# Expert-weight preparation split into w1 and w2 halves, with the residual input loaded and biased one batch earlier

A Trainium2 kernel in raw Bass, reviewed for correctness before it was run.

## The reference

~~~python
import numpy as np
import jax
import jax.numpy as jnp
def _softmax(x, axis=-1):
    return jax.nn.softmax(x, axis=axis)
def _gelu(x):
    return jax.nn.gelu(x, approximate=True)
def _silu(x):
    return jax.nn.silu(x)
def _sigmoid(x):
    return jax.nn.sigmoid(x)
def _layernorm(x, axis=-1, eps=1e-05):
    m = jnp.mean(x, axis=axis, keepdims=True)
    v = jnp.var(x, axis=axis, keepdims=True)
    return (x - m) / jnp.sqrt(v + eps)
def _scatter_add(tgt, idx, src, axis=0):
    return tgt.at[idx].add(src)
def _segment_sum(src, seg, n):
    return jax.ops.segment_sum(src, seg, n)
kernel_name = 'mk_xattn_ffn_d1_seqx_r4_4d04ca'
def setup_inputs(seed: int=0):
    np.random.seed(seed)
    _w = jnp.asarray
    def _rec_inputs():
        import jax
        import jax.numpy as jnp
        _rk = jax.random.key(seed)
        x = -0.0002928 + 1 * jax.random.normal(jax.random.fold_in(_rk, 1), (8, 512, 256), jnp.float32)
        _lenS = 512 - jax.random.randint(jax.random.fold_in(_rk, 7), (8,), 0, max(1, 512 // 4) + 1, jnp.int32)
        _lenS2 = 512 - jax.random.randint(jax.random.fold_in(_rk, 8), (8,), 0, max(1, 512 // 4) + 1, jnp.int32)
        _ctx_1024P = jax.random.normal(jax.random.fold_in(_rk, 11), (8, 16, 256), jnp.float32)
        _ctx_1024c = jax.random.dirichlet(jax.random.fold_in(_rk, 511), 0.3 * jnp.ones((16,), jnp.float32), (8, 512))
        _ctx_1024t = jnp.einsum('bsk,bkd->bsd', _ctx_1024c, _ctx_1024P)
        _ctx_1024t = _ctx_1024t * jax.lax.rsqrt(jnp.mean(jnp.square(_ctx_1024t)) + 1e-12) * 0.953939
        ctx_1024 = -1.39393e-06 + 0.999914 * (_ctx_1024t + 0.3 * jax.random.normal(jax.random.fold_in(_rk, 611), (8, 512, 256), jnp.float32))
        return (x, ctx_1024)
    x, ctx_1024 = _rec_inputs()
    def _L0_xattn_setup():
        import jax, jax.numpy as jnp
        import numpy as np
        B, T, D, H = (2, 512, 256, 16)
        DH = D // H
        key = jax.random.key(seed)
        ks = jax.random.split(key, 11)
        s = 1.0 / np.sqrt(D)
        return {'q': jax.random.normal(ks[0], (B, T, D), jnp.float32), 'k': jax.random.normal(ks[1], (B, T, D), jnp.float32), 'v': jax.random.normal(ks[2], (B, T, D), jnp.float32), 'wq_w': jax.random.normal(ks[3], (D, D), jnp.float32) * s, 'wq_b': jnp.zeros((D,), jnp.float32), 'wk_w': jax.random.normal(ks[4], (D, D), jnp.float32) * s, 'wk_b': jnp.zeros((D,), jnp.float32), 'wv_w': jax.random.normal(ks[5], (D, D), jnp.float32) * s, 'wv_b': jnp.zeros((D,), jnp.float32), 'wo_w': jax.random.normal(ks[6], (D, D), jnp.float32) * s, 'wo_b': jnp.zeros((D,), jnp.float32)}
    _L0_xattn_all = _L0_xattn_setup()
    _L0_xattn_in = {k: v for k, v in _L0_xattn_all.items() if k in ('wq_w', 'wq_b', 'wk_w', 'wk_b', 'wv_w', 'wv_b', 'wo_w', 'wo_b')}
    del _L0_xattn_all
    def _L0_ffn_setup():
        import jax, jax.numpy as jnp
        import numpy as np
        B, S, D, H, E = (2, 512, 256, 1024, 8)
        key = jax.random.key(seed)
        k0, k1, k2, k3 = jax.random.split(key, 4)
        x = jax.random.normal(k0, (B, S, D), dtype=jnp.float32)
        router_w = jax.random.normal(k1, (E, D), dtype=jnp.float32) * 0.02
        w1 = jax.random.normal(k2, (E, D, H), dtype=jnp.float32) * 0.02
        w2 = jax.random.normal(k3, (E, H, D), dtype=jnp.float32) * 0.02
        return {'x': x, 'router_w': router_w, 'w1': w1, 'w2': w2}
    _L0_ffn_all = _L0_ffn_setup()
    _L0_ffn_in = {k: v for k, v in _L0_ffn_all.items() if k in ('router_w', 'w1', 'w2')}
    del _L0_ffn_all
    return {'x': x, 'ctx_1024': ctx_1024, 'L0_xattn_wq_w': _L0_xattn_in['wq_w'], 'L0_xattn_wq_b': _L0_xattn_in['wq_b'], 'L0_xattn_wk_w': _L0_xattn_in['wk_w'], 'L0_xattn_wk_b': _L0_xattn_in['wk_b'], 'L0_xattn_wv_w': _L0_xattn_in['wv_w'], 'L0_xattn_wv_b': _L0_xattn_in['wv_b'], 'L0_xattn_wo_w': _L0_xattn_in['wo_w'], 'L0_xattn_wo_b': _L0_xattn_in['wo_b'], 'L0_ffn_router_w': _L0_ffn_in['router_w'], 'L0_ffn_w1': _L0_ffn_in['w1'], 'L0_ffn_w2': _L0_ffn_in['w2']}
def reference(x, ctx_1024, L0_xattn_wq_w, L0_xattn_wq_b, L0_xattn_wk_w, L0_xattn_wk_b, L0_xattn_wv_w, L0_xattn_wv_b, L0_xattn_wo_w, L0_xattn_wo_b, L0_ffn_router_w, L0_ffn_w1, L0_ffn_w2):
    import jax
    import jax.numpy as jnp
    def _L0_xattn_ref(q, k, v, wq_w, wq_b, wk_w, wk_b, wv_w, wv_b, wo_w, wo_b):
        import jax, jax.numpy as jnp
        import numpy as np
        B, T, D, H = (2, 512, 256, 16)
        DH = D // H
        b, t, d = q.shape
        wq = (q @ wq_w.T + wq_b).reshape(b, t, H, DH)
        wk = (k @ wk_w.T + wk_b).reshape(b, t, H, DH)
        wv = (v @ wv_w.T + wv_b).reshape(b, t, H, DH)
        scores = jnp.einsum('bthd,bshd->bhts', wq, wk) / jnp.sqrt(jnp.float32(DH))
        probs = jax.nn.softmax(scores, axis=-1)
        attn = jnp.einsum('bhts,bshd->bthd', probs, wv)
        attn = attn.reshape(b, t, d)
        return attn @ wo_w.T + wo_b
    def _L0_ffn_ref(x, router_w, w1, w2):
        import jax, jax.numpy as jnp
        import numpy as np
        B, S, D, H, E = (2, 512, 256, 1024, 8)
        b, s, d = x.shape
        e = router_w.shape[0]
        xf = x.reshape(-1, d)
        probs = jax.nn.softmax(xf @ router_w.T, axis=-1)
        topv, topi = jax.lax.top_k(probs, 2)
        topv = topv / (topv.sum(axis=-1, keepdims=True) + 1e-09)
        cw = (jax.nn.one_hot(topi, e, dtype=xf.dtype) * topv[..., None]).sum(axis=1)
        h = jax.nn.gelu(jnp.einsum('td,edh->teh', xf, w1), approximate=False)
        y = jnp.einsum('teh,ehd->ted', h, w2)
        out = jnp.einsum('te,ted->td', cw, y)
        return out.reshape(b, s, d)
    x = x + _L0_xattn_ref(_layernorm(x, axis=-1), ctx_1024, ctx_1024, L0_xattn_wq_w, L0_xattn_wq_b, L0_xattn_wk_w, L0_xattn_wk_b, L0_xattn_wv_w, L0_xattn_wv_b, L0_xattn_wo_w, L0_xattn_wo_b)
    x = x + _L0_ffn_ref(_layernorm(x, axis=-1), L0_ffn_router_w, L0_ffn_w1, L0_ffn_w2)
    return x
_drawn_inputs = setup_inputs
def setup_inputs(seed=0):
    import zlib
    import numpy as np
    out = dict(_drawn_inputs(seed))
    spreads = {'L0_xattn_wq_b': (0.0, 0.397),
     'L0_xattn_wk_b': (0.0, 0.8),
     'L0_xattn_wv_b': (0.0, 0.1),
     'L0_xattn_wo_b': (0.0, 0.1)}
    factors = {}
    for name, (base, spread) in spreads.items():
        noise = np.random.default_rng([zlib.crc32(name.encode()), seed]).standard_normal(out[name].shape)
        drawn = base * np.exp(spread * noise) if base else spread * noise
        out[name] = jnp.asarray(drawn.astype(out[name].dtype))
    for name, factor in factors.items():
        out[name] = (out[name] * factor).astype(out[name].dtype)
    return out
~~~

## The kernel before

This version passed the check below.

Parts that the change does not touch are left out, as marked.

~~~python
from contextlib import ExitStack
import concourse.bass as bass
from concourse import mybir
F32 = mybir.dt.float32
F16 = mybir.dt.float16
BF16 = mybir.dt.bfloat16
I32 = mybir.dt.int32
U32 = mybir.dt.uint32
ALU = mybir.AluOpType
ACT = mybir.ActivationFunctionType
AX = mybir.AxisListType
P = 128
B, T, D = 8, 512, 256
NH, DH = 16, 16
KC = D // P
TT = T // P
E, HID = 8, 1024
HC = HID // P
N = B * T
REGION = N + P
XW = D
W_CW, W_ID, ROWW = XW, XW + E, XW + E + 1
WSC = 256.0
PARTS = 3
RUNS = ((0, 48, 0, 3), (48, 32, 0, 2), (80, 16, 0, 1))
KRUNS = ((0, 48, 0, 3), (48, 32, 1, 3), (80, 16, 2, 3))
ORDER = (2, 3, 0, 1)
KS, KM = 96, 98
QK_STEPS = (1, 3, 6, 7)
HIGH_STEPS = (4, 5, 6, 7, 8, 10, 11, 13)
STEPS = 16
LEAD = 6
EPS = 1e-5
MAXT = 2 * N // P + E
TN = MAXT + 3
def build(nc, x, ctxT, wqT, wkT, wvT, woT, bq, bk, bv, bo, rwT, w1, w2, out):
    scr = [nc.dram_tensor(f"scr_{n}", [B, NH, PARTS, DH, T], BF16).ap() for n in "qk"]
    wsp = nc.dram_tensor("wsp", [E, P, 8 * HID], F16).ap()
    rows_d = nc.dram_tensor("rows_d", [E * REGION, ROWW], F32).ap()
    with ExitStack() as ctx:
        def sb(name, shape, dt=F32):
            return ctx.enter_context(nc.sbuf_tensor(name, shape, dt))
        def ps(name, shape, dt=F32):
            return ctx.enter_context(nc.psum_tensor(name, shape, dt))
        def sem(name):
            return ctx.enter_context(nc.semaphore(name))
# ... lines 47 to 53 left out
        pad_row = sb("pad_row", [P, ROWW])
        wq = sb("wq", [P, KC, D])
        wk = sb("wk", [P, KC, D])
        wv = sb("wv", [P, KC, D])
        wo = sb("wo", [P, KC, D])
        rw = sb("rw", [P, KC, E])
        bqk = sb("bqk", [P, 4])
        bvb = sb("bvb", [P, D])
        bob = sb("bob", [P, D])
        xt = sb("xt", [P, TT, D])
        xr = sb("xr", [P, TT, D])
        ct = sb("ct", [P, KC, T])
        xn = sb("xn", [P, TT, D])
        xnT = sb("xnT", [P, KC, T])
        parts = sb("parts", [P, 4, PARTS, T], BF16)
        rest = sb("rest", [P, 2, T])
# ... lines 70 to 75 left out
        attn = sb("attn", [P, TT, D])
        attnT = sb("attnT", [P, KC, T])
        x1 = sb("x1", [P, TT, D])
        xn2 = sb("xn2", [P, TT, D])
        xn2T = sb("xn2T", [P, KC, T])
        row = sb("row", [P, TT, ROWW])
        row16 = row[:, :, 0:XW].bitcast(F16)
# ... lines 83 to 101 left out
        tab = sb("tab_tiles", [P, 2, E + 1], I32)
        wst = sb("wst", [P, 4 * HID])
        wsh = sb("wsh", [P, 8 * HID], F16)
        whl = [sb(f"whl{q}", [P, 8 * HID], F16) for q in range(2)]
        hf = xt[:].rearrange("p a b -> p (a b)")
        hh = xnT[:].rearrange("p a b -> p (a b)").bitcast(F16)[:, 0:HID]
        hl = xnT[:].rearrange("p a b -> p (a b)").bitcast(F16)[:, HID:2 * HID]
        xrow = sb("xrow", [P, XW])
        xrow2 = xn[:, 0]
        xrow16 = xrow2.bitcast(F16)
        xT = sb("xT", [P, 4 * P], F16)
        meta_cw = sb("meta_cw", [P, 1])
        meta_in = sb("meta_in", [P, 1], U32)
        meta_id = sb("meta_id", [P, 1], U32)
        iota_t = sb("iota_t", [P, TN])
        tt_f = wst[:, 0:2 * TN * (E - 1)].rearrange("p (a t e) -> p a t e", a=2, e=E - 1)
        tt_s = wst[:, 2 * HID:2 * HID + 7 * TN].rearrange("p (a t) -> p a t", a=7)
        tile_tab = sb("tile_tab", [P, 2, TN], I32)
        ys = pvs[:, 0:D]
        A = ps("A", [P, 2, T])
        Bp = ps("Bp", [P, 2, T])
        PV = ps("PV", [P, T])
        M = [ps(f"M{m}", [P, T]) for m in range(3)]
        names = """consts cin cin_k cin_q c_exp x_in xr_in ct_in bn ag lnv_s y0 nw xn_s xnT_ps xnT_sb qk_ps p1 r_s p2 p3
            v_ps v_sb vaug_s a_done red b_done exp pv pve pvt rec_s attn_g attnT_ps attnT_sb o_ps x1_s xb x1_st
            bn2 ag2 lnv2 y02 nw2 xn2_s xh xl xn2T_ps xn2T_sb lgT_ps lgT_sb lg_ps rtc ex mask_s cw_s rank_ps slot
            idw sct maxT neg fin fin2 tabs padd w_in w_s w_h w_l wst_s wprep xrow_in xrow_s t_ps xT_s s1 gelu hh_s hl_s s2 y_s
            meta scat outinit ponce wgt plc passed""".split()
        S = {k: sem("s_" + k) for k in names}
        st_part = [sem(f"s_st{i}") for i in range(4)]
        qk_in = [sem(f"s_qk{g}") for g in range(4)]
        mrow = [sem(f"s_mrow{g}") for g in range(4)]
        wld = [sem(f"s_wld{q}") for q in range(2)]
        def wait(eng, s, value):
            eng.wait_ge(s, value)
            if not isinstance(value, int):
                eng.sem_inc(S["passed"], 1)
        A4 = M[1][:].rearrange("p (q j r) -> p q j r", q=TT, j=4)
        XT16 = M[1][:].bitcast(F16)[:, 0:4 * P]
        def rows_of(m):
            return M[m][:].rearrange("p (a n) -> p a n", a=2)
        block = ctx.enter_context(nc.Block())
        @block.sync
        def _(sp):
            def load_w(w, src, sem_):
                sp.dma_start(w[:], src.rearrange("(c p) n -> p c n", p=P)).then_inc(sem_, 16)
            def load_x(b):
                sp.dma_start(xt[:], x[bass.ds(b, 1)].rearrange("a (t p) d -> p (a t) d", p=P)).then_inc(S["x_in"], 16)
            def load_ct(b):
                sp.dma_start(ct[:], ctxT[bass.ds(b, 1)].rearrange("a (c p) t -> p (a c) t", p=P)).then_inc(S["ct_in"], 16)
            def store_parts(n, i):
                dst, h = scr[i // 2], i % 2
                for c in range(PARTS):
                    wait(sp, (S["p1"], S["p2"], S["p3"])[c], 4 * n + ORDER.index(i) + 1)
                    at = c if i < 2 else PARTS - 1 - c
                    sp.dma_start(dst[bass.ds(n, 1), 8 * h:8 * h + 8, at].rearrange("a h d t -> (a h) d t"),
                                 parts[:, i, c, :]).then_inc(st_part[i], 16)
            def load_stack(n, g, first):
                for i in (g // 2, 2 + g // 2):
                    wait(sp, st_part[i], 48 * (n + 1))
                if not first:
                    wait(sp, S["b_done"], 64 * (n - 1) + 16 * (g + 1))
                for st, src, runs in ((qst, scr[0], RUNS), (kst, scr[1], KRUNS)):
                    for r0, nr, c0, c1 in runs:
                        sp.dma_start(st[r0:r0 + nr, g],
                                     src[bass.ds(n, 1), 4 * g:4 * g + 4, c0:c1].rearrange("a h c d t -> (c d) (a h) t")
                                     ).then_inc(qk_in[g], 16)
            def store_x1(t):
                wait(sp, S["x1_s"], 2 * t + 2)
                sp.dma_start(out[bass.ds(t * T, T)].rearrange("(t p) d -> p t d", p=P), x1[:]).then_inc(S["x1_st"], 16)
            def load_xr(t, first):
                if not first:
                    wait(sp, S["x1_s"], 2 * t)
                sp.dma_start(xr[:], x[bass.ds(t, 1)].rearrange("a (t p) d -> p (a t) d", p=P)).then_inc(S["xr_in"], 16)
            def prep(e, first):
                if not first:
                    wait(sp, S["w_l"], 2 * e)
                sp.dma_start(wst[:, 0:2 * HID].rearrange("p (c n) -> p c n", c=KC),
                             w1[bass.ds(e, 1)].rearrange("a (c p) n -> p (a c) n", p=P)).then_inc(S["w_in"], 16)
                sp.dma_start(wst[:, 2 * HID:4 * HID].rearrange("p (c n) -> p c n", c=HC),
                             w2[bass.ds(e, 1)].rearrange("a (c p) n -> p (a c) n", p=P)).then_inc(S["w_in"], 16)
            def prep_out(e):
                wait(sp, S["w_l"], 2 * e + 2)
                sp.dma_start(wsp[bass.ds(e, 1)].rearrange("a p n -> p (a n)"), wsh[:]).then_inc(S["wprep"], 16)
            load_w(wk, wkT, S["cin_k"])
            load_ct(0)
            for i, bias in enumerate((bk, bq)):
                sp.dma_start(bqk[:, 2 - 2 * i:4 - 2 * i], bias.rearrange("(h p) -> p h", p=P),
                             allow_slow_non_contiguous=True).then_inc(S["cin_k"], 16)
            load_w(wv, wvT, S["cin"])
            for t_, bias in ((bvb, bv), (bob, bo)):
                sp.dma_start(t_[:], bias.rearrange("(a n) -> a n", a=1).to_broadcast([P, D])).then_inc(S["cin"], 16)
            load_w(wo, woT, S["cin"])
            load_w(rw, rwT, S["cin"])
            for i in ORDER[:3]:
                store_parts(0, i)
            load_stack(0, 0, True)
            store_parts(0, ORDER[3])
            wait(sp, S["xn_s"], TT)
            load_x(1)
            wait(sp, S["v_ps"], 2)
            load_ct(1)
            for g in range(1, 4):
                load_stack(0, g, True)
            def batch(b, first, last):
                n, t = b + 1, b - 1
                if not first:
                    load_xr(t, first=(isinstance(b, int) and b == 1))
                    load_stack(b, 3, False)
                prep(b, first)
                if not last:
                    for i in ORDER[:2]:
                        store_parts(n, i)
                    wait(sp, S["xn_s"], TT * (n + 1))
                    load_x((b + 2) % B)
                if not first:
                    store_x1(t)
                if last:
                    load_xr(b, False)
                if not last:
                    store_parts(n, ORDER[2])
                    load_stack(n, 0, False)
                    store_parts(n, ORDER[3])
                    load_stack(n, 1, False)
                    load_stack(n, 2, False)
                    wait(sp, S["v_ps"], 2 * (n + 1))
                    load_ct((b + 2) % B)
                prep_out(b)
            batch(0, True, False)
            batch(1, False, False)
            with sp.Fori(2, B - 1) as b:
                batch(b, False, False)
            batch(B - 1, False, True)
            store_x1(B - 1)
            wait(sp, S["tabs"], 1)
            for e in range(E):
                c = sp.value_load(tab[0:1, 1, e:e + 1], min_val=0, max_val=N)
                sp.dma_start(rows_d[bass.ds(c + e * REGION, P)], pad_row[:]).then_inc(S["padd"], 16)
            wait(sp, S["tabs"], 2)
            def row_at(i):
                return sp.value_load(tile_tab[0:1, 0, bass.ds(i, 1)], min_val=0, max_val=E * REGION - P)
            def load_row(i, at):
                if not isinstance(i, int) or i:
                    wait(sp, S["xrow_s"], i)
                sp.dma_start(xrow[:], rows_d[bass.ds(at, P), 0:XW]).then_inc(S["xrow_in"], 16)
            def load_meta(i):
                at = row_at(i)
                e = sp.value_load(tile_tab[0:1, 1, bass.ds(i, 1)], min_val=0, max_val=E - 1)
                wait(sp, S["y_s"], 2 * i + 2)
                sp.dma_start(meta_cw[:], rows_d[bass.ds(at, P), bass.ds(e + W_CW, 1)],
                             allow_slow_non_contiguous=True).then_inc(S["meta"], 16)
                sp.dma_start(meta_in[:], rows_d[bass.ds(at, P), W_ID:W_ID + 1].bitcast(U32),
                             allow_slow_non_contiguous=True).then_inc(S["meta"], 16)
            at0, at1, at2 = (row_at(i) for i in range(3))
            last = sp.value_load(tab[0:1, 0, E:E + 1], min_val=8, max_val=MAXT)
            wait(sp, S["padd"], 16 * E)
            wait(sp, S["sct"], 16 * 2 * TT * B)
            load_row(0, at0)
            load_row(1, at1)
            load_row(2, at2)
            with sp.Fori(0, last) as i:
                load_row(i + 3, row_at(i + 3))
                load_meta(i)
            wait(sp, S["xrow_in"], last * 16 + 48)
            wait(sp, S["scat"], last * 16 + 16)
        @block.gpsimd
        def _(pool):
# ... lines 269 to 304 left out
            def values(n, g, first):
                wait(pool, S["v_sb"], 2 * n + 2)
                if not first:
                    wait(pool, S["pv"], 16 * (n - 1) + 4 * (g + 1))
                c = slice(4 * DH * g, 4 * DH * g + 4 * DH)
                nc.gpsimd.tensor_tensor(vaug[:, g, :, :, 0:DH], vn[:, :, c].rearrange("p t (h d) -> p t h d", h=4),
                                        bvb[:, c].rearrange("p (a h d) -> p a h d", a=1, h=4)
                                        .to_broadcast([P, TT, 4, DH]), ALU.add).then_inc(S["vaug_s"], 1)
            def expert_low(e, k):
                wait(pool, S["w_h"], 16 * e + 8 * k + 8)
                a, hi, lo = wst[:, 2 * HID * k:2 * HID * k + 2 * HID], 4 * HID * k, 4 * HID * k + 2 * HID
                nc.gpsimd.tensor_tensor(wsh[:, lo:lo + 2 * HID], a, wsh[:, hi:hi + 2 * HID],
                                        ALU.subtract).then_inc(S["w_l"], 1)
            def residual(t):
                wait(pool, S["xr_in"], 16 * (t + 1))
                nc.gpsimd.tensor_tensor(xr[:], xr[:], bob[:].rearrange("p (a d) -> p a d", a=1).to_broadcast([P, TT, D]),
                                        ALU.add).then_inc(S["xb"], 1)
            def rows(t, first):
                wait(pool, S["xn2_s"], TT * (t + 1))
                if not first:
                    wait(pool, S["sct"], 128 * t)
                nc.gpsimd.tensor_copy(row16[:, :, 0:D], xn2[:]).then_inc(S["xh"], 1)
                wait(pool, S["xh"], t + 1)
                nc.gpsimd.tensor_tensor(row16[:, :, D:2 * D], xn2[:], row16[:, :, 0:D], ALU.subtract).then_inc(S["xl"], 1)
                nc.gpsimd.tensor_copy(row[:, :, W_ID].bitcast(I32), tok_id[:, bass.ds(t * TT, TT)]).then_inc(S["idw"], 1)
            def scatter(t):
                wait(pool, S["slot"], t + 1)
                wait(pool, S["cw_s"], t + 1)
                wait(pool, S["xl"], t + 1)
                wait(pool, S["idw"], t + 1)
                for c in range(2):
                    for tt in range(TT):
                        pool.indirect_dma_start(
                            rows_d, bass.IndirectOffsetOnAxis(slots_u[:, c * TT + tt:c * TT + tt + 1], axis=0),
                            row[:, tt, :], None).then_inc(S["sct"], 16)
            for i in ORDER:
                split(0, i, True)
            wait(pool, S["cin"], 16 * 5)
            for g in range(4):
                values(0, g, True)
            def batch(b, first, last):
                n, t = b + 1, b - 1
                if not first:
                    values(b, 3, False)
                    residual(t)
                if not last:
                    for i in ORDER:
                        split(n, i, False)
                if not first:
                    wait(pool, S["wprep"], 16 * b)
                expert_low(b, 0)
                if not first:
                    rows(t, first=(isinstance(b, int) and b == 1))
                expert_low(b, 1)
                if not last:
                    for g in range(3):
                        values(n, g, False)
                if last:
                    residual(b)
                if not first:
                    scatter(t)
            batch(0, True, False)
            batch(1, False, False)
            with pool.Fori(2, B - 1) as b:
                batch(b, False, False)
            batch(B - 1, False, True)
            def load_weights(e, q):
                pool.dma_start(whl[q][:], wsp[bass.ds(e, 1)].rearrange("a p n -> p (a n)")).then_inc(wld[q], 16)
            load_weights(0, 0)
            load_weights(1, 1)
            rows(B - 1, False)
            scatter(B - 1)
            wait(pool, S["wprep"], 16 * E)
            wait(pool, S["tabs"], 1)
            wait(pool, S["x1_st"], 16 * B)
            def expert(e, q, first, last=False):
                lo = pool.value_load(tab[0:1, 0, bass.ds(e, 1)], min_val=0, max_val=MAXT - 1)
                hi = pool.value_load(tab[0:1, 0, bass.ds(e + 1, 1)], min_val=1, max_val=MAXT)
                if not first and not last:
                    wait(pool, S["s2"], lo)
                    load_weights(e + 1, 1 - q)
                with pool.Fori(lo, hi) as i:
                    wait(pool, S["y_s"], 2 * i + 4)
                    pool.indirect_dma_start(out, bass.IndirectOffsetOnAxis(meta_id[:, 0:1], axis=0), ys, None,
                                            compute_op=ALU.add).then_inc(S["scat"], 16)
            expert(0, 0, True)
            expert(1, 1, False)
            with pool.Fori(1, E // 2 - 1) as pair:
                expert(2 * pair, 0, False)
                expert(2 * pair + 1, 1, False)
            expert(E - 2, 0, False)
            expert(E - 1, 1, False, True)
        @block.scalar
        def _(act):
            def copy(dst, src):
                return nc.scalar.activation(dst, src, ACT.Copy)
            act.dma_start(xt[:], x[0:1].rearrange("a (t p) d -> p (a t) d", p=P)).then_inc(S["x_in"], 16)
            act.dma_start(wq[:], wqT.rearrange("(c p) n -> p c n", p=P)).then_inc(S["cin_q"], 16)
# ... lines 403 to 434 left out
                if not first and c == 0:
                    act.wait_ge(S["o_ps"], 2 * t)
                copy(attnT[:, c], M[1][:]).then_inc(S["attnT_sb"], 1)
            def xn2T_copy(t, c, first):
                act.wait_ge(S["xn2T_ps"], 2 * t + c + 1)
                if not first and c == 0:
                    act.wait_ge(S["lgT_ps"], t)
                copy(xn2T[:, c], M[1][:]).then_inc(S["xn2T_sb"], 1)
            def lgT_copy(t, first):
                act.wait_ge(S["lgT_ps"], t + 1)
                if not first:
                    act.wait_ge(S["lg_ps"], t)
                copy(lgT[:], M[2][0:E, :]).then_inc(S["lgT_sb"], 1)
            def router_exp(t, first):
                act.wait_ge(S["rtc"], RT * t + 3)
                if not first:
                    act.wait_ge(S["cw_s"], t)
                nc.scalar.activation(rt[:, 1], rt[:, 0], ACT.Exp).then_inc(S["ex"], 1)
            def max_rows(G, g):
                act.wait_ge(S["neg"], 2 * G + 2)
                for c in range(2):
                    act.dma_start(qst[KS + c:KS + c + 1, g].rearrange("a h t -> a (h t)"),
                                  mneg[:, c, :]).then_inc(mrow[g], 16)
            def expert_high(e, c, first):
                if c == 0:
                    act.wait_ge(S["w_in"], 32 * (e + 1))
                    if not first:
                        act.wait_ge(S["wprep"], 16 * e)
                at = T * c + (2 * HID if c >= 4 else 0)
                a = wst[:, T * c:T * c + T]
                nc.scalar.activation(a, a, ACT.Copy, scale=WSC).then_inc(S["w_h"], 1)
                act.wait_ge(S["w_h"], 16 * e + 2 * c + 1)
                copy(wsh[:, at:at + T], a).then_inc(S["w_h"], 1)
            def batch(b, first, last):
                n, t = b + 1, b - 1
                second = isinstance(b, int) and b == 1
                def middle(s):
                    if s == 2 and not last:
                        rstd(n, 0)
                    if s == 3 and not first:
                        attnT_copy(t, 0, second)
                    if s in (4, 5) and not last:
                        xnT_copy(n, s - 4, False)
                    if s == 9 and not first:
                        xn2T_copy(t, 0, second)
                    if s == 10 and not first:
                        lgT_copy(t, second)
                def end(s):
                    if s in QK_STEPS and not last:
                        part1(n, ORDER[QK_STEPS.index(s)], False)
                    if s == 3 and not first:
                        attnT_copy(t, 1, second)
# ... lines 487 to 512 left out
            part1(0, 3, True, 0)
            for c in range(KC):
                xnT_copy(0, c, True)
            act.wait_ge(S["consts"], 1)
# ... lines 517 to 536 left out
            act.wait_ge(S["xnT_ps"], 2 * B)
            nc.scalar.activation(warm[:], eps_t[:, 0:1], ACT.Gelu).then_inc(S["gelu"], 2)
            act.wait_ge(S["tabs"], 1)
            last = act.value_load(tab[0:1, 0, E:E + 1], min_val=8, max_val=MAXT)
            def row_copy(i):
                act.wait_ge(S["xrow_in"], 16 * i + 16)
                if not isinstance(i, int) or i:
                    act.wait_ge(S["t_ps"], i)
                copy(xrow2, xrow[:]).then_inc(S["xrow_s"], 1)
            row_copy(0)
            row_copy(1)
            with act.Fori(0, last) as i:
                for k in range(2):
                    act.wait_ge(S["s1"], 2 * i + k + 1)
                    act.wait_ge(S["hl_s"], 2 * i + k + 1)
                    nc.scalar.activation(hf[:, T * k:T * k + T], A[:, k, :], ACT.Gelu,
                                         scale=1.0 / WSC).then_inc(S["gelu"], 1)
                row_copy(i + 2)
        @block.vector
        def _(dve):
            v = nc.vector
            def stats_of(src, n, k, tt, wait):
                if wait is not None:
                    dve.wait_ge(*wait)
                v.bn_stats(stats[:, k, tt], src[:, tt]).then_inc(S[("bn", "bn2")[k]], 1)
            def aggregate(n, k):
                for tt in range(TT):
                    wait(dve, S[("bn", "bn2")[k]], TT * n + tt + 1)
                    v.bn_aggr(mv[:, k, tt], stats[:, k, tt]).then_inc(S[("ag", "ag2")[k]], 1)
            def newton(n, k, step):
# ... lines 567 to 577 left out
                if step == 3:
                    v.tensor_tensor(r, y, c_, ALU.mult).then_inc(nw, 1)
            def normalise(dst, src, n, k, wait, tiles=range(TT)):
                dve.wait_ge(S[("nw", "nw2")[k]], 4 * n + 4)
                if wait is not None:
                    dve.wait_ge(*wait)
                for tt in tiles:
                    v.tensor_scalar(dst[:, tt], src[:, tt], mv[:, k, tt, 0:1], nt[:, k, 4, tt:tt + 1],
                                    ALU.subtract, ALU.mult).then_inc(S[("xn_s", "xn2_s")[k]], 1)
            def part_rest(n, i, first, m=2):
# ... lines 588 to 597 left out
            def negate(G):
                dve.wait_ge(S["maxT"], G + 1)
                v.tensor_scalar(mneg[:, 0, :], M[0][0:16, 0:P], -1.0, None, ALU.mult).then_inc(S["neg"], 1)
                dve.wait_ge(S["neg"], 2 * G + 1)
                v.scalar_tensor_tensor(mneg[:, 1, :], M[0][0:16, 0:P], -1.0, mneg[:, 0, :], ALU.mult,
                                       ALU.subtract).then_inc(S["neg"], 1)
            def attend(G, g, b, first):
                dve.wait_ge(S["pvt"], G + 1)
# ... lines 606 to 655 left out
            def weigh(t, step, first):
# ... lines 657 to 681 left out
                if step == 11:
                    if not first:
                        dve.wait_ge(S["sct"], 128 * t)
                    v.tensor_tensor(row[:, :, W_CW:W_CW + E], rt[:, 11], rt[:, 12], ALU.add).then_inc(S["cw_s"], 1)
                    return
                i_.then_inc(S["wgt"], 1)
            def place(t, step, first):
                if not (first and step == 0):
                    dve.wait_ge(S["plc"], (PT - 1) * t + min(step, PT - 2))
                C = M[0][:, 0:TT * E].rearrange("p (t e) -> p t e", e=E)
# ... lines 692 to 704 left out
                if step == 6:
                    if not first:
                        dve.wait_ge(S["sct"], 128 * t)
                    v.tensor_copy(slots_u[:], slots[:]).then_inc(S["slot"], 1)
                    return
# ... lines 710 to 712 left out
            def batch(b, first, last):
                n, t = b + 1, b - 1
                second = isinstance(b, int) and b == 1
                def middle(s):
                    if s % 4 == 2 and not (last and s == 14):
# ... lines 718 to 805 left out
            def link(i_):
                nonlocal kf
                kf += 1
                i_.then_inc(S["fin"], 1)
                dve.wait_ge(S["fin"], kf)
            dve.wait_ge(S["plc"], (PT - 1) * B)
            link(v.tensor_copy(cnt_i[:, 0], base[:, 1]))
# ... lines 813 to 819 left out
            link(v.tensor_copy(tab[:, 0, 1:E + 1], cnt_f[:, 2]))
            v.tensor_copy(tab[:, 1, 0:E], cnt_i[:, 0]).then_inc(S["tabs"], 1)
            def over_tiles(a):
                return a.rearrange("p (a e) -> p a e", a=1).to_broadcast([P, TN, E - 1])
            dve.wait_ge(S["w_l"], 2 * E)
            link(v.tensor_tensor(tt_f[:, 0], iota_t[:].rearrange("p (t a) -> p t a", a=1)
                                 .to_broadcast([P, TN, E - 1]), over_tiles(cnt_f[:, 2, 0:E - 1]), ALU.is_ge))
# ... lines 827 to 834 left out
            link(v.tensor_copy(tile_tab[:, 0], tt_s[:, 6]))
            v.tensor_copy(tile_tab[:, 1], tt_s[:, 0]).then_inc(S["tabs"], 1)
            dve.wait_ge(S["qk_ps"], 4 * B)
            v.memset(xT[:], 0.0).then_inc(S["xT_s"], 1)
            v.memset(hh, 0.0).then_inc(S["hh_s"], 2)
            v.memset(hl, 0.0).then_inc(S["hl_s"], 2)
            v.memset(ys, 0.0).then_inc(S["y_s"], 2)
            dve.wait_ge(S["xT_s"], 1)
            dve.wait_ge(S["hh_s"], 2)
            dve.wait_ge(S["hl_s"], 2)
            dve.wait_ge(S["tabs"], 1)
            last = dve.value_load(tab[0:1, 0, E:E + 1], min_val=8, max_val=MAXT)
            def xT_copy(i):
                dve.wait_ge(S["t_ps"], i + 1)
                v.tensor_copy(xT[:], XT16).then_inc(S["xT_s"], 1)
            def h_split(i, wait_s2):
                for k in range(2):
                    c = slice(T * k, T * k + T)
                    dve.wait_ge(S["gelu"], 2 * i + k + 3)
                    if wait_s2:
                        dve.wait_ge(S["s2"], i)
                    v.tensor_copy(hh[:, c], hf[:, c]).then_inc(S["hh_s"], 1)
                    dve.wait_ge(S["hh_s"], 2 * i + k + 3)
                    v.tensor_tensor(hl[:, c], hf[:, c], hh[:, c], ALU.subtract).then_inc(S["hl_s"], 1)
            def y_scale(i):
                dve.wait_ge(S["s2"], i + 1)
                dve.wait_ge(S["meta"], 32 * i + 32)
                dve.wait_ge(S["scat"], 16 * i + 16)
                v.tensor_copy(meta_id[:], meta_in[:]).then_inc(S["y_s"], 1)
                v.tensor_scalar(ys, PV[:, 0:D], meta_cw[:, 0:1], 1.0 / WSC, ALU.mult,
                                ALU.mult).then_inc(S["y_s"], 1)
            xT_copy(0)
            xT_copy(1)
# ... lines 868 to 874 left out
        def _(pe):
# ... lines 876 to 883 left out
            def qk_piece(n, i, after, m=2):
# ... lines 885 to 888 left out
                else:
                    pe.wait_ge(S["xnT_sb"], 2 * n + 2)
                w, src = ((wq, xnT), (wk, ct))[i // 2]
                h = i % 2
                for c in range(KC):
                    i_ = mm(M[m][:], w[:, c, P * h:P * h + P], src[:, c, :], start=(c == 0), stop=(c == KC - 1))
                i_.then_inc(S["qk_ps"], 1)
            def v_piece(n, h, after, m=2):
                pe.wait_ge(*after)
                for q in range(2):
                    t_ = 2 * h + q
                    for c in range(KC):
                        i_ = mm(rows_of(m)[:, q], ct[:, c, P * t_:P * t_ + P], wv[:, c, :], start=(c == 0), stop=(c == KC - 1))
                i_.then_inc(S["v_ps"], 1)
            def max_piece(G, par, after):
                pe.wait_ge(*after)
                pe.wait_ge(S["red"], 16 * G + 16)
                tr(M[0][0:16, 0:P], mx[:, par].rearrange("p h t -> p (h t)"), ident[:]).then_inc(S["maxT"], 1)
            def pvt_piece(G, after):
                pe.wait_ge(*after)
# ... lines 909 to 918 left out
            def o_piece(t, h, after):
                pe.wait_ge(*after)
                pe.wait_ge(S["attnT_sb"], 2 * t + 2)
                for q in range(2):
                    t_ = 2 * h + q
                    for c in range(KC):
                        i_ = mm(rows_of(2)[:, q], attnT[:, c, P * t_:P * t_ + P], wo[:, c, :], start=(c == 0), stop=(c == KC - 1))
                i_.then_inc(S["o_ps"], 1)
            def xn2T_piece(t, c, after):
# ... lines 928 to 932 left out
            def lgT_piece(t, after):
                pe.wait_ge(*after)
                pe.wait_ge(S["xn2T_sb"], 2 * t + 2)
                for c in range(KC):
                    i_ = mm(M[2][0:E, :], rw[:, c, :], xn2T[:, c, :], start=(c == 0), stop=(c == KC - 1))
                i_.then_inc(S["lgT_ps"], 1)
            def lg_piece(t, after):
# ... lines 940 to 956 left out
            def score_a(b, h, j):
                g = (h // 4) % 4
                if j == 0 and h % 4 == 0:
                    pe.wait_ge(qk_in[g], 96 * (b + 1 + h // 16))
                if not (isinstance(b, int) and b == 0 and h == 0 and j < 2):
                    pe.wait_ge(S["red"], (16 * b + h) * 4 + j - 1)
                mm(A[:, j % 2, :], qst[0:KS, g, h % 4, P * j:P * j + P], kst[0:KS, g, h % 4, :],
# ... lines 964 to 983 left out
            def batch(b, first, last):
                n, t = b + 1, b - 1
                second = isinstance(b, int) and b == 1
                def middle(s):
                    if s % 4 == 2 and not (last and s == 14):
                        G = 4 * b + s // 4 + 1
                        after = (S["neg"], 2 * G)
                        if s == 2 and not (first or second):
                            after = (S["slot"], b - 1)
# ... lines 993 to 1013 left out
                def end(s):
# ... lines 1015 to 1027 left out
                    if s == 10 and not first:
                        lg_piece(t, (S["neg"], 2 * (4 * b + 3) + 2))
                    if s == 14 and not last:
                        v_piece(n, 0, (S["r_s"], 4 * n + 4) if first else (S["lgT_sb"], t + 1))
                    if s == 14 and not first:
                        rank_piece(t, None if last else (S["neg"], 2 * (4 * b + 4) + 2))
                    if s == 15 and not last:
                        v_piece(n, 1, (S["v_sb"], 2 * n + 1))
# ... lines 1036 to 1079 left out
            def turn(i):
                pe.wait_ge(S["xrow_s"], i + 1)
                pe.wait_ge(S["xT_s"], i + 1)
                for c in range(4):
                    i_ = tr(XT16[:, P * c:P * c + P], xrow16[:, P * c:P * c + P], ident16[:])
                i_.then_inc(S["t_ps"], 1)
            def up(i, q):
                pe.wait_ge(S["xT_s"], i + 2)
                for k in range(2):
                    pe.wait_ge(S["gelu"], 2 * i + k + 1)
                    for m in range(4):
                        hc = 4 * k + m
                        terms = [(wp, c, xp) for c in range(KC) for wp, xp in ((0, 0), (0, 1), (1, 0))]
                        for z, (wp, c, xp) in enumerate(terms):
                            i_ = mm(A[:, k, P * m:P * m + P],
                                    whl[q][:, (2 * wp + c) * HID + P * hc:(2 * wp + c) * HID + P * hc + P],
                                    xT[:, (2 * xp + c) * P:(2 * xp + c) * P + P], start=(z == 0), stop=(z == 5))
                    i_.then_inc(S["s1"], 1)
            def down(i, q):
                pe.wait_ge(S["y_s"], 2 * i + 2)
                for k in range(2):
                    pe.wait_ge(S["hl_s"], 2 * i + k + 3)
                    for m in range(4):
                        hc = 4 * k + m
                        for z, (hp, wp) in enumerate(((hh, 0), (hh, 1), (hl, 0))):
                            at = (4 + 2 * wp) * HID + D * hc
                            i_ = mm(PV[:, 0:D], hp[:, P * hc:P * hc + P], whl[q][:, at:at + D],
                                    start=(hc == 0 and z == 0), stop=(hc == HC - 1 and z == 2))
                i_.then_inc(S["s2"], 1)
            pe.wait_ge(S["tabs"], 1)
            pe.wait_ge(S["pve"], 4 * B)
            pe.wait_ge(S["xn2T_sb"], 2 * B)
# ... lines 1112 to 1136 left out
RT = 15
WT = 12
PT = 8
ROUTE_AT = {(11, 0): (1, 2), (11, 1): (2, 3), (11, 2): (3, 4), (11, 3): (4, 5), (12, 0): (5, 7), (12, 1): (7, 8),
            (12, 2): (8, 10), (12, 3): (10, 11), (13, 0): (11, 12), (13, 1): (12, 13), (13, 2): (13, 15)}
WEIGH_AT = {(13, 3): (0, 1), (14, 0): (1, 3), (14, 1): (3, 4), (14, 2): (4, 6), (14, 3): (6, 8), (15, 0): (8, 10),
            (15, 1): (10, 12)}
PLACE_AT = {(15, 2): (0, 2), (15, 3): (2, 4)}
_INS = ["x", "ctxT", "wqT", "wkT", "wvT", "woT", "bq", "bk", "bv", "bo", "rwT", "w1", "w2"]
def kernel(x, ctx_1024, L0_xattn_wq_w, L0_xattn_wq_b, L0_xattn_wk_w, L0_xattn_wk_b, L0_xattn_wv_w, L0_xattn_wv_b,
# ... lines 1147 to 1159 left out
    for name in _INS:
        a = np.ascontiguousarray(arrays[name])
        ins[f"in_{name}"] = a
        args.append(nc.dram_tensor(f"in_{name}", a.shape, mybir.dt.from_np(a.dtype), kind="ExternalInput").ap())
    out = nc.dram_tensor("out_rows", (N + P, D), F32, kind="ExternalOutput").ap()
# ... lines 1165 to 1168 left out
~~~

## The change

The expert-weight staging now moves w1 and w2 separately. Each half of `wst` is reloaded behind a wait for its own low part, and each half of `wsh` is stored behind a wait for that half to be complete. Each load half has its own semaphore, and `wprep` now counts 32 per expert. The residual input `xr` for batch b is loaded and given the output bias during batch b, so that add leaves the front of the next batch's Pool queue.

~~~diff
--- before.py
+++ after.py
@@ -124,14 +124,15 @@
         M = [ps(f"M{m}", [P, T]) for m in range(3)]
         names = """consts cin cin_k cin_q c_exp x_in xr_in ct_in bn ag lnv_s y0 nw xn_s xnT_ps xnT_sb qk_ps p1 r_s p2 p3
             v_ps v_sb vaug_s a_done red b_done exp pv pve pvt rec_s attn_g attnT_ps attnT_sb o_ps x1_s xb x1_st
             bn2 ag2 lnv2 y02 nw2 xn2_s xh xl xn2T_ps xn2T_sb lgT_ps lgT_sb lg_ps rtc ex mask_s cw_s rank_ps slot
-            idw sct maxT neg fin fin2 tabs padd w_in w_s w_h w_l wst_s wprep xrow_in xrow_s t_ps xT_s s1 gelu hh_s hl_s s2 y_s
+            idw sct maxT neg fin fin2 tabs padd w_s w_h w_l wst_s wprep xrow_in xrow_s t_ps xT_s s1 gelu hh_s hl_s s2 y_s
             meta scat outinit ponce wgt plc passed""".split()
         S = {k: sem("s_" + k) for k in names}
         st_part = [sem(f"s_st{i}") for i in range(4)]
         qk_in = [sem(f"s_qk{g}") for g in range(4)]
         mrow = [sem(f"s_mrow{g}") for g in range(4)]
+        w_in = [sem(f"s_w_in{k}") for k in range(2)]
         wld = [sem(f"s_wld{q}") for q in range(2)]
         def wait(eng, s, value):
             eng.wait_ge(s, value)
             if not isinstance(value, int):
@@ -172,18 +173,18 @@
             def load_xr(t, first):
                 if not first:
                     wait(sp, S["x1_s"], 2 * t)
                 sp.dma_start(xr[:], x[bass.ds(t, 1)].rearrange("a (t p) d -> p (a t) d", p=P)).then_inc(S["xr_in"], 16)
-            def prep(e, first):
-                if not first:
-                    wait(sp, S["w_l"], 2 * e)
-                sp.dma_start(wst[:, 0:2 * HID].rearrange("p (c n) -> p c n", c=KC),
-                             w1[bass.ds(e, 1)].rearrange("a (c p) n -> p (a c) n", p=P)).then_inc(S["w_in"], 16)
-                sp.dma_start(wst[:, 2 * HID:4 * HID].rearrange("p (c n) -> p c n", c=HC),
-                             w2[bass.ds(e, 1)].rearrange("a (c p) n -> p (a c) n", p=P)).then_inc(S["w_in"], 16)
-            def prep_out(e):
-                wait(sp, S["w_l"], 2 * e + 2)
-                sp.dma_start(wsp[bass.ds(e, 1)].rearrange("a p n -> p (a n)"), wsh[:]).then_inc(S["wprep"], 16)
+            def prep(e, k, first):
+                if not first:
+                    wait(sp, S["w_l"], 2 * e - 1 + k)
+                src = (w1, w2)[k][bass.ds(e, 1)].rearrange("a (c p) n -> p (a c) n", p=P)
+                sp.dma_start(wst[:, 2 * HID * k:2 * HID * k + 2 * HID].rearrange("p (c n) -> p c n", c=(KC, HC)[k]),
+                             src).then_inc(w_in[k], 16)
+            def prep_out(e, k):
+                wait(sp, S["w_l"], 2 * e + k + 1)
+                c = slice(4 * HID * k, 4 * HID * k + 4 * HID)
+                sp.dma_start(wsp[bass.ds(e, 1), :, c].rearrange("a p n -> p (a n)"), wsh[:, c]).then_inc(S["wprep"], 16)
             load_w(wk, wkT, S["cin_k"])
             load_ct(0)
             for i, bias in enumerate((bk, bq)):
                 sp.dma_start(bqk[:, 2 - 2 * i:4 - 2 * i], bias.rearrange("(h p) -> p h", p=P),
@@ -205,29 +206,30 @@
                 load_stack(0, g, True)
             def batch(b, first, last):
                 n, t = b + 1, b - 1
                 if not first:
-                    load_xr(t, first=(isinstance(b, int) and b == 1))
                     load_stack(b, 3, False)
-                prep(b, first)
+                prep(b, 0, first)
                 if not last:
                     for i in ORDER[:2]:
                         store_parts(n, i)
                     wait(sp, S["xn_s"], TT * (n + 1))
                     load_x((b + 2) % B)
+                prep(b, 1, first)
                 if not first:
                     store_x1(t)
-                if last:
-                    load_xr(b, False)
+                load_xr(b, first)
                 if not last:
                     store_parts(n, ORDER[2])
                     load_stack(n, 0, False)
                     store_parts(n, ORDER[3])
                     load_stack(n, 1, False)
+                prep_out(b, 0)
+                if not last:
                     load_stack(n, 2, False)
                     wait(sp, S["v_ps"], 2 * (n + 1))
                     load_ct((b + 2) % B)
-                prep_out(b)
+                prep_out(b, 1)
             batch(0, True, False)
             batch(1, False, False)
             with sp.Fori(2, B - 1) as b:
                 batch(b, False, False)
@@ -345,23 +347,21 @@
             def batch(b, first, last):
                 n, t = b + 1, b - 1
                 if not first:
                     values(b, 3, False)
-                    residual(t)
                 if not last:
                     for i in ORDER:
                         split(n, i, False)
                 if not first:
-                    wait(pool, S["wprep"], 16 * b)
+                    wait(pool, S["wprep"], 32 * b)
                 expert_low(b, 0)
                 if not first:
                     rows(t, first=(isinstance(b, int) and b == 1))
                 expert_low(b, 1)
                 if not last:
                     for g in range(3):
                         values(n, g, False)
-                if last:
-                    residual(b)
+                residual(b)
                 if not first:
                     scatter(t)
             batch(0, True, False)
             batch(1, False, False)
@@ -373,9 +373,9 @@
             load_weights(0, 0)
             load_weights(1, 1)
             rows(B - 1, False)
             scatter(B - 1)
-            wait(pool, S["wprep"], 16 * E)
+            wait(pool, S["wprep"], 32 * E)
             wait(pool, S["tabs"], 1)
             wait(pool, S["x1_st"], 16 * B)
             def expert(e, q, first, last=False):
                 lo = pool.value_load(tab[0:1, 0, bass.ds(e, 1)], min_val=0, max_val=MAXT - 1)
@@ -455,12 +455,12 @@
                 for c in range(2):
                     act.dma_start(qst[KS + c:KS + c + 1, g].rearrange("a h t -> a (h t)"),
                                   mneg[:, c, :]).then_inc(mrow[g], 16)
             def expert_high(e, c, first):
-                if c == 0:
-                    act.wait_ge(S["w_in"], 32 * (e + 1))
-                    if not first:
-                        act.wait_ge(S["wprep"], 16 * e)
+                if c % 4 == 0:
+                    act.wait_ge(w_in[c // 4], 16 * (e + 1))
+                if c == 0 and not first:
+                    act.wait_ge(S["wprep"], 32 * e)
                 at = T * c + (2 * HID if c >= 4 else 0)
                 a = wst[:, T * c:T * c + T]
                 nc.scalar.activation(a, a, ACT.Copy, scale=WSC).then_inc(S["w_h"], 1)
                 act.wait_ge(S["w_h"], 16 * e + 2 * c + 1)
~~~

## The check

The check is the build for the chip, then a run in the instruction-level simulator with its race detector on. The run must end, and the outputs must be finite and agree with the reference within bounds. The ways it can end:

A. it passes
B. a data race: two accesses to the same memory (SBUF, PSUM or DRAM) that nothing orders, a PSUM bank conflict among them
C. a semaphore race: a wait that different increments can meet, or an increment or clear that is not ordered with a wait and can change what the wait sees
D. deadlock or hang: instructions wait on each other for ever, whether the build finds the cycle, the simulator stops, or the run times out
E. NaN or inf turns up in an output or on the way
F. wrong values: finite, but they differ from the reference by more than the check allows
G. a read of memory that was never written or still holds another tile's data, or an access out of bounds
H. the build refuses the kernel: no space, an operand or instruction that the hardware rules do not allow, or a check of the builder such as low-precision accumulation
I. the chip stops the program with an error

## The review, before the run

**wst halves.** SP writes them, ScalarE scales them in place and Pool reads them.
- `prep(e, k)` waits `w_l >= 2*e - 1 + k`. `expert_low(e-1, 0)` makes the count 2e-1 and `expert_low(e-1, 1)` makes it 2e, so each half is released by its own last reader.
- ScalarE's accesses come before that reader through `w_h >= 16*e + 8*k + 8`.
- `expert_high` uses `wst[:, T*c:T*c+T]`. Chunks 0..3 cover columns 0..2047 and 4..7 cover 2048..4095, which matches `w_in[c // 4]`.
- Expert 0 skips the wait, which is right for fresh buffers.

**w_in.** Each semaphore gets one DMA of 16 per expert and is waited on at `16 * (e + 1)`. The next DMA on `w_in[k]` needs `w_l` 2e+1+k, which lies behind Pool's `w_h` wait and so behind ScalarE's wait. Two loads never share a count. The old `S["w_in"]` is gone, and both uses in view were converted.

**wsh and wprep.**
- `prep_out(e, k)` stores columns 4096k..4096k+4095, which is exactly that half's high and low parts. It waits `2*e + k + 1`, the increment of `expert_low(e, k)`.
- The two stores of one expert may overlap on `wprep`, but every wait in view is a multiple of 32, the total issued so far.
- The next store needs `w_l` 2e+3, behind Pool's wait for `32 * b` and, through `w_h`, behind ScalarE's. No later store can fill the count.
- The final wait is `32 * E` = 256 = 8 × 2 × 16. `load_weights(0, 0)` and `(1, 1)` run after Pool has seen 32·7 = 224, so rows 0 and 1 of `wsp` have landed.

**xr.**
- `load_xr(b, first)` waits `x1_s >= 2b`, which means both halves of batch b-1 have consumed `xr`.
- `residual(b)` waits `xr_in >= 16*(b+1)` and raises `xb` to b+1. The sequence 0..7 is still covered once each.
- The next increment of `xb` needs the next load, which needs the `x1` that waited for the previous one.
- `bob` is in before batch 0, since Pool waits `cin` for 16·5.

**Deadlock.** This is where the reordering could hurt.
- The second load now stands behind `store_parts` for two pieces and `wait(sp, S["xn_s"], TT * (n + 1))`, while ScalarE needs it at step 8 (`HIGH_STEPS[4]`).
- The two pieces come from `part1` at steps 1 and 3. The normalised tile precedes `xnT_copy` at steps 4 and 5.
- Pool's `split` stands only behind `values(b, 3)`, which needs the previous batch. Nothing the load needs lies after step 8.
- `prep_out(b, 0)` stands before `load_stack(n, 2)` and needs chunks 0..3 (steps 4..7), the splits and the previous `wprep`. SP has already issued everything those need. That stack is first read at head 8 of the next batch.
- `residual(b)` waits on a load that SP issues right after `store_x1(t)`. That needs `xb` from the previous Pool batch, so no cycle forms.
- In the last batch every `not last` part drops out, and both loads and both stores remain.

**Shapes.** The w1 half is `[128, 2, 1024]` and the w2 half is `[128, 8, 256]`, as before. `wsp[..., c]` folds only a size-1 leading dimension, as the old store did. There is one semaphore more in total.

**Numerics and PSUM.** The arithmetic is unchanged, and no bank or PSUM wait is touched. The later reuse of `wst` for `tt_f` still waits `w_l >= 2 * E`.

**Least trust.** The SP order around `prep(b, 1, first)` deserves the least, because it adds new dependencies to a ScalarE wait. After it come the parts not shown, where another use of `xr` in batch 0 or of the old `wprep` unit could sit. Nothing in view suggests either.

Chances: A 88%, B 3%, C 2%, D 3%, E 0.5%, F 1%, G 0.5%, H 1.5%, I 0.5%.

Forecast: A

## The result

The version passed the check.

## Which parts matter

Each of these was run through the same check:

- the change without its part at lines 354 to 363 (from `wait(pool, S["wprep"], 16 * b)`) of the kernel before: deadlocked ("DeadlockException: Deadlock detected! / simulate(): machine quiescent with 24 timeline(s) still parked — deadlock: /   core 0 I-1778: parked on SemWait { wait: SyncWait { sync_type: semaphore, id: 126, ant_name: Some("s_b_done"), wait_mode: sem_ge_imm, wait_value: Some(87), wait_reg: None }, receive_overhead_ns: 8 }")

## Why

The full version passed, so no reachable fault showed in this run. The reasons below are read from the printed lines. One run with a part left out tests one of them.

**Residual input.** `residual(b)` is now the only place that raises `xb`, once per batch, after `wait(pool, S["xr_in"], 16 * (t + 1))`. SP's `load_xr(b, first)` supplies that count. It waits `x1_s` at 2b, and `store_x1(t)` with t = b − 1 has already waited for the same value just before, so it adds no stall on SP. Pool reaches its wait late in the batch: from the second batch on, `rows(t)` stands ahead of `residual(b)` and waits `xn2_s`, which by its name follows the `x1` of batch t; the Vector calls that make it are not printed.

The run without lines 354 to 363 decides how much hangs on this. It keeps the removal of `residual(t)` at the head of the Pool batch but restores `if last: residual(b)`, so `xb` is not raised in batches 0 to 6.
- By the printed order, SP in batch 1 runs `prep(b, 1, first)`, then stops at `store_x1(t)`, waiting `x1_s` for 2.
- Pool in batch 0 and batch 1 has no `residual` anywhere.
- The add that makes `x1` should wait for `xb` at 1, but its lines are not printed. The one raise left is in the last batch, which Pool does not reach, so SP waits for an add that waits for Pool.

The printed park is on `s_b_done` at 87. `load_stack` counts that semaphore at 64 per batch, so 87 lies in the second batch, where the first `x1` is due. That park fits a follower, but the message counts 24 parked timelines and shows only this one, so it does not show where the stall began.

**Unit of `wprep`.** Two stores of 16 now complete per expert. Pool and ScalarE wait `32 * b` and `32 * e`, the total issued at that point. The next store, `prep_out(e, 0)`, needs `w_l` 2e + 1, which lies behind both waits, so a later store cannot fill the count. Leaving Pool at `16 * b` would make that wait ask for only half of the total issued. ScalarE's `32 * e` would still protect the bytes, because `expert_low` waits `w_h`. That slip was in the run with the part left out, but the missing residual stopped the run, so its own effect is not run.

**`wst` halves.** `wait(sp, S["w_l"], 2 * e - 1 + k)` releases half 0 after `expert_low(e-1, 0)` and half 1 after `expert_low(e-1, 1)`. With `2 * e - 1` for both halves this wait alone would not cover `expert_low(e-1, 1)` for the `w2` load, though SP has already waited `w_l` at `2 * e` in `prep_out(e-1, 1)` (not run).

**Load counts.** Each half has its own `w_in[k]`, waited at `16 * (e + 1)`. With one shared semaphore, a wait for the first half could be met by engine completions of both loads (not run). The Trainium skill page "DMA: Bandwidth & Descriptors" describes this hazard for two transfers in flight on one semaphore.

**SP order.** `prep_out(b, 0)` stands after both loads of its expert, so it does not wait for a load that SP has still to issue. Placing it before `prep(b, 0, first)` would close a cycle (not run).

The evidence does not settle whether each reordered SP line is needed on its own, nor whether the change is faster.

## On a chip

No run on a chip is shown, so real DMA completion order and the speed of the new schedule stay open. The DMA skill page says that only the full increment of 16 means all data has landed; the new waits in the code ask for the total issued so far on their semaphore, so nothing shown points to a new risk there.

## The review in hindsight

The review forecast A, which was right. A step that carries much of it was the counting per expert: `w_in[k]` at `16 * (e + 1)`, `wprep` at `32 * b`, and the argument that the next store comes "behind Pool's wait for `32 * b`", which closes early satisfaction by a later transfer.

Its check that `residual(b)` "raises `xb` to b+1" and that "The sequence 0..7 is still covered once each" named the property the run with the part left out breaks: without one residual per batch the program stops in the second batch.

It put least trust in the SP order around `prep(b, 1, first)`. No run shown tests that order separately. It could have closed the residual's place on Pool more firmly by noting that `rows(t)` already waits on `xn2_s` ahead of it. That is an omission of support, not an error.

## What to carry to other kernels

When a stage is moved to another trip of a loop, list every trip, first and last included, and check that the old call is removed and the new one added exactly once per trip; a removal without its matching addition ended here in a deadlock. When one DMA becomes two on a shared semaphore, rescale every wait to the total issued and show that the next transfer cannot start before that wait is met. Where a wait must tell the two apart, give each its own semaphore, since the DMA skill page shows that completions of transfers in flight mix in one count.
